# A change to a kernel

A Trainium2 kernel in raw Bass. Each change is traced through the code before it is run; then its result is given, and at the end why.

## The inputs

From the reference program:

~~~python
kernel_name = 'mk_decoder_preln_d1_seqx_r8_b2b85b'
~~~

The reference program's inputs, by name, type and shape:

~~~text
x: float32 [32, 56, 256]
ctx_2048: float32 [32, 1500, 256]
mask_BxS2_ik0: int32 [32, 1500]
L0_attn_W_kvd: float32 [256, 64]
L0_attn_b_kvd: float32 [64]
L0_attn_W_ku: float32 [64, 2048]
L0_attn_b_ku: float32 [2048]
L0_attn_W_vu: float32 [64, 2048]
L0_attn_b_vu: float32 [2048]
L0_attn_W_kr: float32 [64, 1024]
L0_attn_b_kr: float32 [1024]
L0_attn_W_qd: float32 [256, 192]
L0_attn_b_qd: float32 [192]
L0_attn_W_qu: float32 [192, 2048]
L0_attn_b_qu: float32 [2048]
L0_attn_W_qr: float32 [192, 1024]
L0_attn_b_qr: float32 [1024]
L0_attn_W_o: float32 [2048, 256]
L0_attn_b_o: float32 [256]
L0_xattn_Wq: float32 [256, 256]
L0_xattn_bq: float32 [256]
L0_xattn_Wk: float32 [256, 256]
L0_xattn_bk: float32 [256]
L0_xattn_Wv: float32 [256, 256]
L0_xattn_bv: float32 [256]
L0_xattn_Wo: float32 [256, 256]
L0_xattn_bo: float32 [256]
L0_xattn_ln_gamma: float32 [256]
L0_xattn_ln_beta: float32 [256]
L0_xattn_residual_scale: float32 []
L0_ffn_w_gating: float32 [2, 256, 1024]
L0_ffn_w_linear: float32 [1024, 256]
~~~

## The kernel

This version passes the check below. Parts that the changes do not touch are left out, as marked.

~~~python
from contextlib import ExitStack
import numpy as np
import concourse.bass as bass
from concourse import mybir
F32 = mybir.dt.float32
F32R = mybir.dt.float32r
BF16 = mybir.dt.bfloat16
FP8 = mybir.dt.float8e4
I32 = mybir.dt.int32
ACT = mybir.ActivationFunctionType
ALU = mybir.AluOpType
AX_X = mybir.AxisListType.X
P = 128
B, S, H = 32, 56, 256
KT = H // P
PAIRS = B // 2
T = 2 * S
SUP = 4
PPS = PAIRS // SUP
N = PPS * T
NH = 16
HD, RD, KVC, QC = 128, 64, 64, 192
HR = RD // 2
A_SCALE = 1.0 / float(np.sqrt(HD + RD))
QUADS = NH // 4
PPR = 2
ROUNDS = PAIRS // PPR
NR = PPR * T
UNITS = PPR * QUADS
# ... lines 30 to 32 left out
TILES = CL // TK
CHUNKS = 3
CK = CL // CHUNKS
# ... lines 36 to 46 left out
def build(nc, d, out):
    with ExitStack() as ctx:
        banks = ctx.enter_context(nc.psum_tensor("banks", [P, 8, 512], F32))
        bank = [banks[:, i, :] for i in range(8)]
        X = ctx.enter_context(nc.sbuf_tensor("X", [T, PAIRS, H], F32))
# ... lines 52 to 58 left out
    def sb(name, shape, dt=F32):
        return stack.enter_context(nc.sbuf_tensor(f"{tag}_{name}", shape, dt))
    def sem(name):
        return stack.enter_context(nc.semaphore(f"{tag}_{name}"))
# ... lines 63 to 70 left out
def norm_vector(nc, dve, n, rows):
# ... lines 72 to 76 left out
    dve.wait_ge(n["aggregated"], PAIRS)
    nc.vector.tensor_scalar(n["var"][:, :], n["mv"][:, :, 1], EPS, None, ALU.add).then_inc(n["var_ready"], 1)
    dve.wait_ge(n["sd_ready"], 1)
    nc.vector.reciprocal(n["rstd"][:, :], n["sd"][:, :]).then_inc(n["rstd_ready"], 1)
# ... lines 81 to 87 left out
def transpose_rows(nc, pe, XN, ident, bank, xn_ready, bank_read, turned):
    n = 0
    for s in range(SUP):
        pe.wait_ge(xn_ready, PPS * (s + 1))
        for kt in range(KT):
# ... lines 93 to 97 left out
            mm.then_inc(turned, 1)
            n += 1
def transpose_copies(nc, act, XT, bank, bank_read, turned):
    for n in range(SUP * KT):
        s, kt = n // KT, n % KT
        act.wait_ge(turned, n + 1)
        nc.scalar.activation(XT[:, kt, s * N:(s + 1) * N], bank[n % 4][:, 0:N], ACT.Copy).then_inc(bank_read, 1)
def latent_attention(nc, d, mem):
    bank, X, DL, ident, banks = mem
    with ExitStack() as stack:
        sb, sem = tools(nc, stack, "la")
        WD = sb("WD", [P, KT, H])
        bD = sb("bD", [P, 2])
        Aq = [[sb(f"Aq{i}{part}", [P, NH, P], F32R) for i in range(2)] for part in ("high", "low")]
        U = [sb(f"U{i}", [P, NH]) for i in range(2)]
        BQ = sb("BQ", [P, NH])
        CC = sb("CC", [T, NH])
        WKR = [sb(f"WKR{part}", [P, NH * RD], F32R) for part in ("high", "low")]
        AqS = [[sb(f"AqS{i}{part}", [P, NH * RD], F32R) for i in range(2)] for part in ("high", "low")]
        WKS = [sb(f"WKS{part}", [P, NH * RD], F32R) for part in ("high", "low")]
        BKR = sb("BKR", [P, NH // 2])
        BQS = sb("BQS", [P, NH // 2])
        BKS = sb("BKS", [P, NH // 2])
        WVO = sb("WVO", [P, NH // 2, H])
        OB = sb("OB", [T, H])
        COS = sb("COS", [P, S])
        SIN = sb("SIN", [P, S])
        MASK = sb("MASK", [T, T])
        XT = sb("XT", [P, KT, B * S])
# ... lines 127 to 129 left out
def fold_weights(nc, d, mem, la):
    bank, X, DL, ident, banks = mem
    XT, WD, bD, Aq, AqS, U, BQ, CC, WKR, WKS, BKR, BQS, BKS, WVO, OB, COS, SIN, MASK = la
    ATTN_LOADS = 16
    with ExitStack() as stack:
        sb, sem = tools(nc, stack, "fw")
# ... lines 136 to 154 left out
        xn_ready, turned, bank_read = sem("xn_ready"), sem("turned"), sem("bank_read")
# ... lines 156 to 158 left out
        with nc.Block() as block:
            @block.sync
            def _(sp):
# ... lines 162 to 172 left out
                sp.dma_start(bD[:, :], d["b_d"]).then_inc(attn_in, 16)
# ... lines 174 to 177 left out
                sp.dma_start(BKR[:, :], d["b_kr"]).then_inc(attn_in, 16)
                sp.dma_start(COS[:, :], d["cos"]).then_inc(attn_in, 16)
                sp.dma_start(SIN[:, :], d["sin"]).then_inc(attn_in, 16)
                sp.dma_start(MASK[:, :], d["mask_add"]).then_inc(attn_in, 16)
# ... lines 182 to 187 left out
                sp.dma_start(KRW[P - KVC:P, :], d["W_kr"]).then_inc(attn_in, 16)
                sp.wait_ge(attn_in, 16 * ATTN_LOADS)
            @block.gpsimd
            def _(pool):
# ... lines 192 to 196 left out
                nc.gpsimd.tensor_tensor(PROD[:, :], BQU[:, :], KUA[:, :, KVC], ALU.mult).then_inc(prod_ready, 1)
                nc.gpsimd.tensor_copy(BVB[:, :, :], BVU[:, :].unsqueeze(2).to_broadcast([P, NH, T])).then_inc(bvb_ready, 1)
                for i, (high, low, whole) in enumerate(((Aq[0][0], Aq[1][0], AW[0]), (Aq[0][1], Aq[1][1], AW[1]))):
                    pool.wait_ge(high_ready, i + 1)
                    nc.gpsimd.tensor_tensor(low[:, :, :], whole[:, :, :], high[:, :, :], ALU.subtract).then_inc(low_ready, 1)
                pool.wait_ge(high_ready, 3)
                nc.gpsimd.tensor_tensor(WKR[1][:, :], KRW[:, :], WKR[0][:, :], ALU.subtract).then_inc(low_ready, 1)
            @block.vector
            def _(dve):
# ... lines 206 to 210 left out
                for j in range(QUADS):
                    for i, rows in enumerate((P, QC - P)):
# ... lines 213 to 216 left out
                        nc.vector.tensor_copy(U[i][0:rows, 4 * j:4 * j + 4].rearrange("p (a b) -> p a b", b=2), a[:, :, :, KVC]).then_inc(qa_read, 1)
# ... lines 218 to 225 left out
                nc.vector.tensor_copy(CC[:, :], bank[6][0:T, 0:NH]).then_inc(small_read, 1)
                dve.wait_ge(small_done, 3)
                nc.vector.tensor_tensor(OB[:, :], bank[7][0:T, 0:H], BO[:, :], ALU.add).then_inc(small_read, 1)
            @block.scalar
            def _(act):
                norm_scalar(nc, act, n1)
                transpose_copies(nc, act, XT, bank, bank_read, turned)
                act.wait_ge(qa_read, 2 * QUADS)
                act.wait_ge(attn_in, 16 * ATTN_LOADS)
                for i in range(2):
                    nc.scalar.activation(Aq[0][i][:, :, :], AW[i][:, :, :], ACT.Copy).then_inc(high_ready, 1)
                nc.scalar.activation(WKR[0][:, :], KRW[:, :], ACT.Copy).then_inc(high_ready, 1)
                for part in range(2):
# ... lines 239 to 241 left out
                    for half in range(2):
                        other = slice((1 - half) * HR, (2 - half) * HR)
                        for i in range(2):
                            dst = AqS[part][i][:, :].rearrange("p (k b a r) -> p k b a r", b=2, a=2, r=HR)
                            for b in range(2):
                                cols = slice(b * RD + other.start, b * RD + other.stop)
                                nc.scalar.activation(dst[:, :, b, half, :], Aq[part][i][:, b::2, cols], ACT.Copy)
                        w = [t[part][:, :].rearrange("p (h a r) -> p h a r", a=2, r=HR) for t in (WKS, WKR)]
                        mm = nc.scalar.activation(w[0][:, :, half, :], w[1][:, :, 1 - half, :], ACT.Copy)
                mm.then_inc(swapped_ready, 1)
                for i in range(NH // 4):
                    act.wait_ge(vo_done, i + 1)
                    nc.scalar.activation(WVO[:, 2 * i:2 * i + 2, :],
                                         bank[i % 4][:, 0:2 * H].rearrange("p (a n) -> p a n", a=2), ACT.Copy).then_inc(vo_read, 1)
            @block.tensor
            def _(pe):
                pe.wait_ge(fold_in, 16 * 7)
                for j in range(QUADS):
                    for i, rows in enumerate((slice(0, P), slice(P, QC))):
                        if j:
                            pe.wait_ge(qa_read, 2 * j - 1 + i)
                        for q in range(4):
                            h = 4 * j + q
                            mm = nc.tensor.matmul(bank[4 + i][0:rows.stop - rows.start, q * (KVC + 1):(q + 1) * (KVC + 1)],
                                                  QUT[:, h, rows], KUA[:, h, :], start=True, stop=True)
                        mm.then_inc(qa_done, 1)
                for h in range(NH):
                    lo = (1 - h % 2) * RD
                    mm = nc.tensor.matmul(bank[6][lo:lo + KVC, h // 2:h // 2 + 1], KUA[:, h, 0:KVC], BQU[:, h:h + 1],
# ... lines 271 to 281 left out
                transpose_rows(nc, pe, XN, ident, bank, xn_ready, bank_read, turned)
                pe.wait_ge(bank_read, SUP * KT)
                for i in range(NH // 4):
                    for a in range(2):
                        for half in range(2):
                            h = 4 * i + 2 * a + half
                            mm = nc.tensor.matmul(bank[i % 4][half * KVC:(half + 1) * KVC, a * H:(a + 1) * H],
                                                  VUT[:, h, :], WO[:, h, :], start=True, stop=True)
                    mm.then_inc(vo_done, 1)
def latent_loop(nc, mem, la):
    bank, X, DL, ident, banks = mem
    XT, WD, bD, Aq, AqS, U, BQ, CC, WKR, WKS, BKR, BQS, BKS, WVO, OB, COS, SIN, MASK = la
    S_BANK, T_BANK, Z_BANK, O_BANK = 4, 5, 6, 7
    PER_SLOT = 5
    C_TILES, TURNED, CONSTS = 0, 2 + PER_SLOT, 3 + PER_SLOT
    TILES_ = 4 + PER_SLOT * UNITS
    READS = TILES_ - 2
    assert TILES_ % 4 == 0
    def place(k, kind):
        return 2 + PER_SLOT * k + kind + (2 if k else 0)
    query_at = {place(k, q): 2 * k + q for k in range(UNITS) for q in range(2)}
    with ExitStack() as stack:
        sb, sem = tools(nc, stack, "ll")
        C = [sb(f"C{i}", [P, NR]) for i in range(2)]
        CP = [[sb(f"C{i}{part}", [P, NR], F32R) for i in range(2)] for part in ("high", "low")]
        Q = [sb(f"Q{i}", [P, NH, NR]) for i in range(2)]
        K = [sb(f"K{i}", [P, NH, NR]) for i in range(2)]
        QR = [sb(f"QR{i}", [P, NR]) for i in range(2)]
# ... lines 310 to 316 stand in the diff
        PE_ = [sb(f"PE{i}", [T, 4, T]) for i in range(2)]
        SUM = [sb(f"SUM{i}", [T, 4]) for i in range(2)]
        RI = [sb(f"RI{i}", [T, 4]) for i in range(2)]
        PN = [sb(f"PN{i}", [T, 4, T]) for i in range(2)]
        PT = [sb(f"PT{i}", [T, 4, T]) for i in range(2)]
        ZZ = [sb(f"ZZ{i}", [P, NH // 2, T]) for i in range(2)]
        TO = [sb(f"TO{i}", [T, H]) for i in range(2)]
# ... lines 324 to 330 stand in the diff
            body(0, 0, True, False, False)
            body(1, 1, True, True, False)
            with eng.Fori(1, ROUNDS // 2) as i:
                body(i * 2, 0, True, True, True)
                body(i * 2 + 1, 1, True, True, True)
            body(ROUNDS, 0, False, True, True)
        def rope_rows(h):
            return slice(0, RD) if h % 2 == 0 else slice(RD, P)
        def latent_rows(h):
            return slice(RD, P) if h % 2 == 0 else slice(0, RD)
        def by_seq(table, rows):
            return table[rows, :].unsqueeze(1).to_broadcast([rows.stop - rows.start, NR // S, S])
        def seqs(ap):
            return ap.rearrange("p (b s) -> p b s", s=S)
        def heads(ap):
            return ap.rearrange("p (h t) -> p h t", h=4)
        with nc.Block() as block:
            @block.tensor
            def _(pe):
                def split_products(dst, stationary, moving, tiles):
                    for n, i in enumerate(tiles):
                        for a, c in ((0, 0), (0, 1), (1, 0)):
                            mm = nc.tensor.matmul(dst, stationary(a, i), moving(c, i), start=(n == 0 and a == c),
                                                  stop=(n == len(tiles) - 1 and a == 1))
                    return mm
                def await_bank(r, tile, first):
                    old, at = (r, tile - 4) if tile >= 4 else (r - 1, tile - 4 + TILES_)
# ... lines 358 to 364 stand in the diff
                        pe.wait_ge(abs_ready, old * NH + query_at[at] + 1)
                def project_latents(r, par, first):
                    for m in range(2):
                        await_bank(r, C_TILES + m, first)
                        for kt in range(KT):
                            mm = nc.tensor.matmul(bank[m][:, 0:NR], WD[:, kt, m * P:(m + 1) * P],
                                                  XT[:, kt, bass.ds(r * NR, NR)], start=(kt == 0), stop=(kt == KT - 1))
                        mm.then_inc(c_done, 1)
                def token_rows(r, par, first):
                    await_bank(r, TURNED, first)
                    for p in range(PPR):
                        mm = nc.tensor.transpose(bank[TURNED % 4][0:T, p * P:(p + 1) * P], C[1][:, p * T:(p + 1) * T], ident[:, :])
                    mm.then_inc(tile_done, 1)
                    await_bank(r, CONSTS, first)
                    for p in range(PPR):
                        for i in range(2):
                            mm = nc.tensor.matmul(bank[CONSTS % 4][0:T, p * NH:(p + 1) * NH], C[i][:, p * T:(p + 1) * T],
                                                  U[i][:, :], start=(i == 0), stop=(i == 1))
                    mm.then_inc(tile_done, 1)
                def tile(r, k, kind, first):
                    at = place(k, kind)
                    await_bank(r, at, first)
                    dst = bank[at % 4]
                    def latents(c, i):
                        return CP[c][i][:, :]
                    if kind < 2:
                        mm = split_products(dst[:, 0:NR], lambda a, i: Aq[a][i][:, 2 * k + kind, :], latents, (0, 1))
                    elif kind == 2:
                        mm = split_products(dst[:, 0:NR], lambda a, i: AqS[a][i][:, k * P:(k + 1) * P], latents, (0, 1))
                    else:
                        w = WKR if kind == 3 else WKS
                        mm = split_products(dst[:, 0:NR], lambda a, i: w[a][:, k * P:(k + 1) * P], latents, (1,))
                    mm.then_inc(tile_done, 1)
                def scores(par, u, k):
                    p, j = k // QUADS, k % QUADS
                    for q in range(4):
                        h = 4 * j + q
                        mm = nc.tensor.matmul(bank[S_BANK][0:T, q * T:(q + 1) * T], Q[1 - par][:, h, p * T:(p + 1) * T],
                                              K[1 - par][:, h, p * T:(p + 1) * T], start=True, stop=True)
                    mm.then_inc(s_done, 1)
                def transposes(u, k):
                    pe.wait_ge(pn_ready, u + 1)
                    for q in range(4):
                        mm = nc.tensor.transpose(bank[T_BANK][0:T, q * T:(q + 1) * T], PN[k % 2][:, q, :], ident[0:T, 0:T])
                    mm.then_inc(t_done, 1)
                def values(par, u, k):
                    pe.wait_ge(pt_ready, u + 1)
                    for half in range(2):
# ... lines 413 to 419 stand in the diff
                                              start=(m == 0), stop=(m == NH // 2 - 1))
                    mm.then_inc(o_done, 1)
                def round_(r, par, project, attend, older):
                    first = not attend
                    if project:
                        project_latents(r, par, first)
# ... lines 426 to 432 stand in the diff
                        if attend:
                            if before:
# ... lines 435 to 465 stand in the diff
                        pe.wait_ge(pt_ready, u)
                        transposes(u, UNITS - 1)
# ... lines 468 to 474 stand in the diff
                def probabilities(u, k):
                    act.wait_ge(nmax_ready, u + 1)
                    for q in range(4):
                        ex = nc.scalar.activation(PE_[k % 2][:, q, :], SC[k % 2][:, q, :], ACT.Exp,
                                                  bias=NM[k % 2][:, q:q + 1], scale=A_SCALE, accum_out=SUM[k % 2][:, q:q + 1])
                    ex.then_inc(exp_done, 1)
                def turned(u, k):
                    act.wait_ge(t_done, u + 1)
                    nc.scalar.activation(PT[k % 2][:, :, :], heads(bank[T_BANK][0:T, 0:4 * T]), ACT.Copy).then_inc(pt_ready, 1)
                def latent_half(r, par, k, q):
                    h = 2 * k + q
                    rows = latent_rows(h)
                    at = place(k, q)
                    act.wait_ge(tile_done, r * READS + at - 1)
# ... lines 489 to 517 stand in the diff
                        turned(u, UNITS - 1)
                rounds(act, round_)
            @block.vector
            def _(dve):
                def cosines(r, k, kind, dst, rows, bias):
                    at = place(k, kind)
                    dve.wait_ge(tile_done, r * READS + at - 1)
                    return nc.vector.scalar_tensor_tensor(out=seqs(dst), in0=seqs(bank[at % 4][rows, 0:NR]), scalar=bias[rows, :],
                                                          in1=by_seq(COS, rows), op0=ALU.add, op1=ALU.mult)
                def sines(r, k, kind, dst, bias):
                    at = place(k, kind)
# ... lines 529 to 543 stand in the diff
                    nc.vector.tensor_copy(ZZ[p][:, 2 * j:2 * j + 2, :], bank[Z_BANK][:, 0:2 * T].rearrange("p (a t) -> p a t", a=2)).then_inc(z_ready, 1)
                def residual(pair, p):
                    dve.wait_ge(o_done, pair + 1)
                    nc.vector.tensor_tensor(TO[p][:, :], bank[O_BANK][0:T, 0:H], OB[:, :], ALU.add).then_inc(o_read, 1)
                    dve.wait_ge(o_read, pair + 1)
# ... lines 549 to 597 stand in the diff
                        if q:
                            pool.wait_ge(rope_ready, before + 1)
                        rows = rope_rows(h)
# ... lines 601 to 633 stand in the diff
    with ExitStack() as stack:
        sb, sem = tools(nc, stack, "xa")
        WO = sb("WO", [P, KT, H])
        WK, WV = ([sb(f"{w}{part}", [P, KT, H], F32R) for part in ("high", "low")] for w in ("WK", "WV"))
        bq, bk, bv = (sb(b, [P, KT]) for b in ("bq", "bk", "bv"))
        BO = sb("BO", [T, H])
        RS = sb("RS", [T, 1])
        QT = [sb(f"QT{part}", [P, KT, B * S], F32R) for part in ("high", "low")]
        D8 = sb("D8", [P, HPT])
        D4 = sb("D4", [P, 4])
        SCL = sb("SCL", [TK, B * TILES])
        BIA = sb("BIA", [TK, B * TILES])
        xa = (WK, WV, WO, bk, bv, BO, RS, QT, D8, D4, SCL, BIA)
        cross_queries(nc, d, mem, xa, bq)
        cross_loop(nc, d, mem, xa)
def cross_queries(nc, d, mem, xa, bq):
    bank, X, DL, ident, banks = mem
    WK, WV, WO, bk, bv, BO, RS, QT, D8, D4, SCL, BIA = xa
    with ExitStack() as stack:
        sb, sem = tools(nc, stack, "xq")
        XN = sb("XN", [T, PAIRS, H])
        XT = sb("XT", [P, KT, B * S])
# ... lines 656 to 663 left out
        xn_ready, turned, bank_read = sem("xn_ready"), sem("turned"), sem("bank_read")
        q_done, q_high, q_read = sem("q_done"), sem("q_high"), sem("q_read")
        mask_step, rs_step, high_ready, low_ready = sem("mask_step"), sem("rs_step"), sem("high_ready"), sem("low_ready")
        with nc.Block() as block:
            @block.sync
            def _(sp):
# ... lines 670 to 673 left out
                sp.dma_start(MI[:, :], d["mask"]).then_inc(mask_in, 16)
                sp.wait_ge(w_in, 16 * 11)
            @block.vector
            def _(dve):
                norm_vector(nc, dve, n2, X)
                for g in range(PAIRS):
# ... lines 680 to 683 left out
                nc.vector.tensor_scalar(BO[:, :], BO0[:, :], RS[:, 0:1], None, ALU.mult).then_inc(rs_step, 1)
                for n in range(SUP * KT):
                    s, m = n // KT, n % KT
                    at = slice(s * N, (s + 1) * N)
                    dve.wait_ge(q_high, n + 1)
                    nc.vector.scalar_tensor_tensor(out=QT[1][:, m, at], in0=bank[4 + n % 4][:, 0:N], scalar=bq[:, m:m + 1],
                                                   in1=QT[0][:, m, at], op0=ALU.add, op1=ALU.subtract).then_inc(q_read, 1)
            @block.gpsimd
            def _(pool):
# ... lines 693 to 697 left out
                nc.gpsimd.tensor_scalar(SCL[:, :], AT[:, :], 1.0 / float(np.sqrt(XD)), None, ALU.mult).then_inc(mask_step, 1)
                nc.gpsimd.tensor_scalar(BIA[:, :], AT[:, :], CLIP, -CLIP, ALU.mult, ALU.add).then_inc(mask_step, 1)
                for i, (parts, whole) in enumerate(((WK, WK0), (WV, WV0))):
                    pool.wait_ge(high_ready, i + 1)
                    nc.gpsimd.tensor_tensor(parts[1][:, :, :], whole[:, :, :], parts[0][:, :, :], ALU.subtract).then_inc(low_ready, 1)
            @block.scalar
            def _(act):
                act.wait_ge(w_in, 16 * 11)
                for parts, whole in ((WK, WK0), (WV, WV0)):
                    nc.scalar.activation(parts[0][:, :, :], whole[:, :, :], ACT.Copy).then_inc(high_ready, 1)
                norm_scalar(nc, act, n2)
                transpose_copies(nc, act, XT, bank, bank_read, turned)
                for n in range(SUP * KT):
                    s, m = n // KT, n % KT
                    act.wait_ge(q_done, n + 1)
                    nc.scalar.activation(QT[0][:, m, s * N:(s + 1) * N], bank[4 + n % 4][:, 0:N], ACT.Identity,
                                         bias=bq[:, m:m + 1]).then_inc(q_high, 1)
# ... lines 715 to 727 left out
def cross_loop(nc, d, mem, xa):
    bank, X, DL, ident, banks = mem
    WK, WV, WO, bk, bv, BO, RS, QT, D8, D4, SCL, BIA = xa
    KV_BANK, O_BANK, D_BANK = (4, 5), 6, 7
# ... lines 732 to 734 left out
    with ExitStack() as stack:
        sb, sem = tools(nc, stack, "xl")
# ... lines 737 to 758 left out
        s_done, exp_done, clipped, summed = sem("s_done"), sem("exp_done"), sem("clipped"), sem("summed")
        pv_done, den_done, o_read, d_read, post = (sem(s) for s in ("pv_done", "den_done", "o_read", "d_read", "post"))
# ... lines 761 to 772 left out
        with nc.Block() as block:
            @block.sync
            def _(sp):
                def load(b):
                    return sp.dma_start(CTX[:, :, :], d["ctxT"][bass.ds(b, 1), :, :].rearrange("b (k p) n -> p (b k) n", p=P))
                def pair(g, first, last):
# ... lines 779 to 786 left out
            def _(pool):
                nc.gpsimd.memset(ONES[:, :], 1.0).then_inc(ones_ready, 1)
                def pair(g, first, last):
                    for j in range(2):
                        b = g * 2 + j
                        if not first:
                            pool.wait_ge(s_done, g * 2 * TILES - 2 * TILES + (j + 1) * TILES)
                            pool.wait_ge(exp_done, g * 2 * TILES - 2 * TILES + (j + 1) * TILES)
# ... lines 795 to 800 left out
                        at = bass.ds(g * 2 * TILES + j * TILES, TILES)
                        nc.gpsimd.tensor_copy(SCB[j][:, :], SCL[:, at])
                        nc.gpsimd.tensor_copy(BIB[j][:, :], BIA[:, at]).then_inc(mb_ready, 1)
                pairs(pool, pair)
            @block.tensor
            def _(pe):
# ... lines 807 to 826 left out
                def project(g):
# ... lines 828 to 837 left out
                def pair(g, first, last):
                    for j in range(2):
# ... lines 840 to 842 left out
                        before = not (first and j == 0)
# ... lines 844 to 859 left out
                        for t in range(TILES):
# ... lines 861 to 865 left out
                            if t >= 2 or before:
                                pe.wait_ge(exp_done, n - 1)
# ... lines 868 to 874 left out
                            mm.then_inc(s_done, 1)
                            if t >= LAG:
                                if t == LAG and before:
                                    pe.wait_ge(o_read, b)
# ... lines 879 to 888 left out
            def _(act):
                def high_piece(b, j, i):
                    return nc.scalar.activation(piece(CH[j], i), piece(CTX, i), ACT.Copy).then_inc(ctx_high, 1)
                def pair(g, first, last):
                    for j in range(2):
                        b = g * 2 + j
                        for i in range(KS):
                            c, m = i // KT, i % KT
                            act.wait_ge(k_done, b * KS + i + 1)
                            nc.scalar.activation(KH[:, m, c * CK:(c + 1) * CK], bank[KV_BANK[m]][:, 0:CK], ACT.Identity,
                                                 bias=bk[:, m:m + 1]).then_inc(kh_ready, 1)
                        act.wait_ge(mb_ready, b + 1)
                        for t in range(TILES):
                            n = g * 2 * TILES + j * TILES + t
                            act.wait_ge(v_done, n + 1)
                            nc.scalar.activation(V[t % PR][:, :], bank[KV_BANK[t % 2]][0:TK, 0:H], ACT.Copy).then_inc(v_ready, 1)
                            act.wait_ge(s_done, n + 1)
# ... lines 906 to 912 left out
                            nc.scalar.activation(PB[t % PR][:, :, :], banks[0:TK, sb0:sb0 + KT, 0:QW], ACT.Exp,
                                                 scale=SCB[j][:, t:t + 1], bias=BIB[j][:, t:t + 1]).then_inc(exp_done, 1)
# ... lines 915 to 924 left out
            def _(dve):
                def clip_and_sum(b, j, n, t):
                    dve.wait_ge(exp_done, n + 1)
                    pt = PB[t % PR][:, :, :]
                    nc.vector.tensor_scalar(pt, pt, E_HI, E_LO, ALU.min, ALU.max).then_inc(clipped, 1)
                    if t >= 1:
# ... lines 931 to 934 left out
                        nc.vector.tensor_tensor(ACC[j][:, :, :], prev[:, :, :], pt, ALU.add).then_inc(summed, 1)
                diag4 = D4[:, :].unsqueeze(2).to_broadcast([P, 4, S])
                def read_output(b):
# ... lines 938 to 941 left out
                    mm.then_inc(o_read, 1)
                def normalize_output(b, j):
# ... lines 944 to 947 left out
                    dve.wait_ge(o_read, b + 1)
                    nc.vector.tensor_reduce(OR[:, :, :], OM[:, :, :, :].rearrange("p k h s -> p k s h"), AX_X, ALU.add).then_inc(post, 1)
                    dve.wait_ge(d_read, b + 1)
                    nc.vector.tensor_reduce(DR[:, :, :], DM[:, :, :, :].rearrange("p k h s -> p k s h"), AX_X, ALU.add).then_inc(post, 1)
                    dve.wait_ge(post, b * POST + 2)
                    nc.vector.scalar_tensor_tensor(out=DE[:, :, :], in0=DR[:, :, :], scalar=1e-8, in1=DR[:, :, :],
                                                   op0=ALU.mult, op1=ALU.add).then_inc(post, 1)
                    dve.wait_ge(post, b * POST + 3)
                    nc.vector.reciprocal(RD_[:, :, :], DE[:, :, :]).then_inc(post, 1)
                    dve.wait_ge(post, b * POST + 4)
                    nc.vector.tensor_tensor(CR[:, :, :], OR[:, :, :], RD_[:, :, :], ALU.mult).then_inc(post, 1)
                    dve.wait_ge(post, b * POST + 5)
                    nc.vector.tensor_tensor(CN[:, :, j * S:(j + 1) * S], CR[:, :, :], bv[:, :].unsqueeze(2).to_broadcast([P, KT, S]),
                                            ALU.add).then_inc(cn_ready, 1)
                    nc.vector.tensor_scalar(RD_[:, 0, 0:1], CR[:, 0, 0:1], 0.0, None, ALU.mult).then_inc(post, 1)
                def read_delta(g):
                    dve.wait_ge(delta_done, g + 1)
                    nc.vector.scalar_tensor_tensor(out=DL[:, bass.ds(g, 1), :], in0=bank[D_BANK][0:T, 0:H].unsqueeze(1),
                                                   scalar=RS[:, 0:1], in1=BO[:, :].unsqueeze(1),
                                                   op0=ALU.mult, op1=ALU.add).then_inc(delta_ready, 1)
                def low_piece(b, j, i):
                    dve.wait_ge(ctx_high, b * KS + i + 1)
                    nc.vector.tensor_tensor(piece(CW[j], i), piece(CTX, i), piece(CH[j], i), ALU.subtract).then_inc(ctx_low, 1)
                def pair(g, first, last):
                    for j in range(2):
                        b = g * 2 + j
                        n0 = g * 2 * TILES + j * TILES
                        before = not (first and j == 0)
                        for i in range(KS):
# ... lines 977 to 981 left out
                            at = slice(c * CK, (c + 1) * CK)
                            nc.vector.scalar_tensor_tensor(out=KW[:, m, at], in0=bank[KV_BANK[m]][:, 0:CK], scalar=bk[:, m:m + 1],
                                                           in1=KH[:, m, at], op0=ALU.add, op1=ALU.subtract).then_inc(k_ready, 1)
# ... lines 985 to 1002 left out
def feed_forward(nc, d, mem, out):
    bank, X, DL, ident, banks = mem
    with ExitStack() as stack:
        sb, sem = tools(nc, stack, "ff")
# ... lines 1007 to 1012 left out
        with ExitStack() as inner:
# ... lines 1014 to 1022 left out
            turned, bank_read, id_ready = semi("turned"), semi("bank_read"), semi("id_ready")
            wq_half, wq_step = semi("wq_half"), semi("wq_step")
            with nc.Block() as block:
# ... lines 1026 to 1034 left out
                def _(act):
                    act.wait_ge(w_in, 64)
                    nc.scalar.activation(IDB[:, :], ident[:, :], ACT.Copy).then_inc(id_ready, 1)
                    norm_scalar(nc, act, nd)
                    norm_scalar(nc, act, n3)
                    for i, (src, _dst, n) in enumerate(parts):
                        if i:
                            act.wait_ge(wq_step, 4)
                        nc.scalar.activation(HF[:, 0:n], src[:, 0:n], ACT.Copy, scale=0.5, saturate=False).then_inc(wq_half, 1)
                    for n in range(SUP * KT):
                        s, kt = n // KT, n % KT
                        act.wait_ge(turned, n + 1)
# ... lines 1047 to 1079 left out
                def _(pe):
                    pe.wait_ge(id_ready, 1)
                    n = 0
                    for s in range(SUP):
                        pe.wait_ge(xq_ready, PPS * (s + 1))
                        for kt in range(KT):
                            if n >= 4:
                                pe.wait_ge(bank_read, n - 3)
                            dst = bank[n % 4][:, 0:N // 2].bitcast(BF16)
# ... lines 1089 to 1207 left out
def kernel(**inputs):
# ... lines 1209 to 1213 left out
    def heads(w):
        return w.T.reshape(NH, HD, -1).transpose(1, 0, 2)
# ... lines 1216 to 1242 left out
~~~

## The check

Each version is built for the chip and then run in the instruction-level simulator with its race detector on. The run must end, and the outputs must be finite and agree with the reference within bounds. A version can fail by a data race, a semaphore race, a deadlock, NaN or inf, wrong values, a read of memory that it has not written, or a refusal by the build. The simulator fills memory that was never written with NaN and refuses most reads of bytes that still belong to an earlier tile. The race detector takes semaphore waits and drains, with what follows from them, as order. Queue order serves between TensorE's matmuls and transposes, except in the row-tile case below; on another engine it does not order a compute instruction's write after an earlier compute instruction's read, whatever the distance. It also counts as data races, when nothing orders them, two engines on one PSUM bank and 32-partition quadrant, reads included; two matmuls from different row tiles of one tiling mode into one bank and quadrant; and two Pool instructions in which different Q7 cores both read or both write the same 16 partitions, the cores being counted from each operand's start partition. A wait on an engine's compute instruction covers its earlier compute instructions. Most reads of SBUF or PSUM bytes last written under another tensor's name are refused, padding included.

## Change 1, to the kernel above

~~~diff
--- before.py
+++ after.py
@@ -310,7 +310,8 @@
         KR = [sb(f"KR{i}", [P, NR]) for i in range(2)]
         KV = [sb(f"KV{i}", [T, PPR, KVC]) for i in range(2)]
         CQ = [sb(f"CQ{i}", [T, PPR, NH]) for i in range(2)]
-        CM = [sb(f"CM{i}", [T, 4, T]) for i in range(2)]
+        CQS = [sb(f"CQS{i}", [T, PPR, NH]) for i in range(2)]
+        MC = [sb(f"MC{i}", [T, 4]) for i in range(2)]
         SC = [sb(f"SC{i}", [T, 4, T]) for i in range(2)]
         MX = [sb(f"MX{i}", [T, 4]) for i in range(2)]
         NM = [sb(f"NM{i}", [T, 4]) for i in range(2)]
@@ -324,7 +325,7 @@
         c_done, c_read, c_low = sem("c_done"), sem("c_read"), sem("c_low")
         tile_done, tile_read = sem("tile_done"), sem("tile_read")
         abs_ready, kabs_ready, rope_ready = sem("abs_ready"), sem("kabs_ready"), sem("rope_ready")
-        cm_ready, s_done, s_masked, max_ready, nmax_ready = (sem(s) for s in ("cm_ready", "s_done", "s_masked", "max_ready", "nmax_ready"))
+        cqs_ready, mc_ready, s_done, s_masked, max_ready, nmax_ready = (sem(s) for s in ("cqs_ready", "mc_ready", "s_done", "s_masked", "max_ready", "nmax_ready"))
         exp_done, rsum_ready, pn_ready, t_done, pt_ready = (sem(s) for s in ("exp_done", "rsum_ready", "pn_ready", "t_done", "pt_ready"))
         z_done, z_ready, o_done, o_read, x_added = (sem(s) for s in ("z_done", "z_ready", "o_done", "o_read", "x_added"))
         def rounds(eng, body):
@@ -358,7 +359,8 @@
                     if first and tile < 4:
                         return
                     if at < 2:
-                        pe.wait_ge(c_read, old * 4 + 2 * at + 2)
+                        pe.wait_ge(c_read, old * 4 + at + 3)
+                        pe.wait_ge(c_low, old * 2 + at + 1)
                         return
                     pe.wait_ge(tile_read, old * READS + at - 1)
                     if at in query_at:
@@ -413,7 +415,7 @@
                         mm = nc.tensor.matmul(bank[Z_BANK][half * KVC:(half + 1) * KVC, 0:2 * T],
                                               KV[par][:, k // QUADS, :], PT[k % 2][:, half::2, :], start=True, stop=True)
                     mm.then_inc(z_done, 1)
-                def output(pair, u, p):
+                def output(u, p):
                     pe.wait_ge(z_ready, u + 1)
                     for m in range(NH // 2):
                         mm = nc.tensor.matmul(bank[O_BANK][0:T, 0:H], ZZ[p][:, m, :], WVO[:, m, :],
@@ -426,7 +428,7 @@
                     if attend:
                         pe.wait_ge(rope_ready, r * 2 * NH)
                         pe.wait_ge(abs_ready, r * NH)
-                        pe.wait_ge(kabs_ready, r * 2)
+                        pe.wait_ge(kabs_ready, r * 4)
                     for k in range(UNITS):
                         u = (r - 1) * UNITS + k
                         before = attend and (k >= 1 or older)
@@ -435,31 +437,30 @@
                                 pe.wait_ge(s_masked, u)
                             scores(par, u, k)
                         if k == 0 and project:
-                            pe.wait_ge(c_read, r * 4 + 4)
+                            pe.wait_ge(c_read, r * 4 + 2)
                             pe.wait_ge(c_low, r * 2 + 2)
                         if k == 1 and project:
+                            pe.wait_ge(c_read, r * 4 + 4)
                             token_rows(r, par, first)
-                        if attend and (k >= 2 or older) and (k - 2) % QUADS == QUADS - 1:
-                            p = ((k - 2) // QUADS) % 2
-                            pair = (r - 1) * PPR + (k - 2) // QUADS
-                            if older:
-                                pe.wait_ge(o_read, pair)
-                            output(pair, u - 2, p)
                         if project:
                             tile(r, k, 0, first)
+                            tile(r, k, 1, first)
                         if before:
                             if k >= 2 or older:
                                 pe.wait_ge(pt_ready, u - 1)
                             transposes(u - 1, k - 1)
+                        if attend and (k >= 2 or older) and (k - 2) % QUADS == QUADS - 1:
+                            if older:
+                                pe.wait_ge(o_read, (r - 1) * PPR + (k - 2) // QUADS)
+                            output(u - 2, ((k - 2) // QUADS) % 2)
                         if project:
-                            tile(r, k, 1, first)
                             tile(r, k, 2, first)
+                            tile(r, k, 3, first)
                         if before:
                             if k >= 2 or older:
                                 pe.wait_ge(z_ready, u - 1)
                             values((1 - par) if k >= 1 else par, u - 1, (k - 1) % UNITS)
                         if project:
-                            tile(r, k, 3, first)
                             tile(r, k, 4, first)
                     if not project:
                         u = ROUNDS * UNITS - 1
@@ -468,7 +469,7 @@
                         pe.wait_ge(z_ready, u)
                         values(1 - par, u, UNITS - 1)
                         pe.wait_ge(o_read, PAIRS - 1)
-                        output(PAIRS - 1, u, (PAIRS - 1) % 2)
+                        output(u, (PAIRS - 1) % 2)
                 rounds(pe, round_)
             @block.scalar
             def _(act):
@@ -489,29 +490,29 @@
                     nc.scalar.activation(Q[par][rows, h, :], bank[at % 4][rows, 0:NR], ACT.Identity, bias=BQ[rows, h:h + 1]).then_inc(abs_ready, 1)
                 def round_(r, par, project, attend, older):
                     if project:
-                        for m in range(2):
-                            act.wait_ge(c_done, r * 2 + m + 1)
-                            for dst in (C[m], CP[0][m]):
-                                nc.scalar.activation(dst[:, :], bank[m][:, 0:NR], ACT.Identity, bias=bD[:, m:m + 1]).then_inc(c_read, 1)
+                        for n, dst in enumerate((CP[0], C)):
+                            for m in range(2):
+                                if n == 0:
+                                    act.wait_ge(c_done, r * 2 + m + 1)
+                                nc.scalar.activation(dst[m][:, :], bank[m][:, 0:NR], ACT.Identity, bias=bD[:, m:m + 1]).then_inc(c_read, 1)
                     for k in range(UNITS):
                         u = (r - 1) * UNITS + k
+                        if project:
+                            if k % 2 == 0:
+                                act.wait_ge(c_read, r * 4 + 4)
+                                b, a = (k // 2) % 2, k // 4
+                                nc.scalar.activation(K[par][latent_rows(b), 8 * a + b:8 * a + 8:2, :],
+                                                     C[1][P - KVC:P, :].unsqueeze(1).to_broadcast([KVC, 4, NR]), ACT.Copy).then_inc(kabs_ready, 1)
+                            latent_half(r, par, k, 0)
+                            latent_half(r, par, k, 1)
+                        if attend and (k >= 1 or older):
+                            if k >= 3 or older:
+                                act.wait_ge(z_done, u - 2)
+                            turned(u - 1, k - 1)
                         if attend:
                             if k >= 2 or older:
                                 act.wait_ge(pn_ready, u - 1)
                             probabilities(u, k)
-                        if project:
-                            if k == 0:
-                                act.wait_ge(c_read, r * 4 + 4)
-                                kv = C[1][P - KVC:P, :].unsqueeze(1).to_broadcast([KVC, NH // 2, NR])
-                                for b in range(2):
-                                    nc.scalar.activation(K[par][latent_rows(b), b::2, :], kv, ACT.Copy).then_inc(kabs_ready, 1)
-                            latent_half(r, par, k, 0)
-                        if attend and (k >= 1 or older):
-                            if k >= 3 or older:
-                                act.wait_ge(z_done, u - 2)
-                            turned(u - 1, k - 1)
-                        if project:
-                            latent_half(r, par, k, 1)
                     if not project:
                         u = ROUNDS * UNITS - 1
                         act.wait_ge(z_done, u - 1)
@@ -529,15 +530,25 @@
                     dve.wait_ge(tile_done, r * READS + at - 1)
                     nc.vector.scalar_tensor_tensor(out=seqs(dst), in0=seqs(bank[at % 4][:, 0:NR]), scalar=bias[:, k:k + 1],
                                                    in1=by_seq(SIN, slice(0, P)), op0=ALU.add, op1=ALU.mult).then_inc(tile_read, 1)
-                def mask_and_max(u, k):
-                    i = k % 2
+                def mask(u, k):
                     dve.wait_ge(s_done, u + 1)
-                    dve.wait_ge(cm_ready, u + 1)
-                    nc.vector.tensor_tensor(SC[i][:, :, :], heads(bank[S_BANK][0:T, 0:4 * T]), CM[i][:, :, :], ALU.add).then_inc(s_masked, 1)
+                    nc.vector.tensor_tensor(SC[k % 2][:, :, :], heads(bank[S_BANK][0:T, 0:4 * T]),
+                                            MASK[:, :].unsqueeze(1).to_broadcast([T, 4, T]), ALU.add).then_inc(s_masked, 1)
+                def maximum(u, k):
                     dve.wait_ge(s_masked, u + 1)
-                    nc.vector.tensor_reduce(MX[i][:, :], SC[i][:, :, :], AX_X, ALU.max).then_inc(max_ready, 1)
+                    nc.vector.tensor_reduce(MX[k % 2][:, :], SC[k % 2][:, :, :], AX_X, ALU.max).then_inc(max_ready, 1)
+                def full_maximum(par, u, k):
+                    p, j = k // QUADS, k % QUADS
                     dve.wait_ge(max_ready, u + 1)
-                    nc.vector.tensor_scalar(NM[i][:, :], MX[i][:, :], -A_SCALE, None, ALU.mult).then_inc(nmax_ready, 1)
+                    nc.vector.tensor_tensor(MC[k % 2][:, :], MX[k % 2][:, :], CQ[1 - par][:, p, 4 * j:4 * j + 4], ALU.add).then_inc(mc_ready, 1)
+                def exp_offset(par, u, k):
+                    p, j = k // QUADS, k % QUADS
+                    dve.wait_ge(mc_ready, u + 1)
+                    nc.vector.scalar_tensor_tensor(out=NM[k % 2][:, :], in0=MC[k % 2][:, :], scalar=-A_SCALE,
+                                                   in1=CQS[1 - par][:, p, 4 * j:4 * j + 4], op0=ALU.mult, op1=ALU.add).then_inc(nmax_ready, 1)
+                def reciprocals(u, k):
+                    dve.wait_ge(exp_done, u + 1)
+                    nc.vector.reciprocal(RI[k % 2][:, :], SUM[k % 2][:, :]).then_inc(rsum_ready, 1)
                 def take_values(u, k):
                     p, j = (k // QUADS) % 2, k % QUADS
                     dve.wait_ge(z_done, u + 1)
@@ -549,49 +560,66 @@
                     xg = X[:, bass.ds(pair, 1), :]
                     nc.vector.tensor_tensor(xg, xg, TO[p][:, :].unsqueeze(1), ALU.add).then_inc(x_added, 1)
                 def round_(r, par, project, attend, older):
+                    if project:
+                        for m in range(2):
+                            dve.wait_ge(c_read, r * 4 + m + 1)
+                            nc.vector.scalar_tensor_tensor(out=CP[1][m][:, :], in0=bank[m][:, 0:NR], scalar=bD[:, m:m + 1],
+                                                           in1=CP[0][m][:, :], op0=ALU.add, op1=ALU.subtract).then_inc(c_low, 1)
                     for k in range(UNITS):
                         u = (r - 1) * UNITS + k
+                        before = attend and (k >= 1 or older)
+                        if before:
+                            reciprocals(u - 1, k - 1)
                         if attend:
-                            if k >= 2 or older:
-                                dve.wait_ge(exp_done, u - 1)
-                            mask_and_max(u, k)
+                            mask(u, k)
+                        if project and k == 1:
+                            dve.wait_ge(tile_done, r * READS + TURNED - 1)
+                            nc.vector.tensor_copy(KV[par][:, :, :], bank[TURNED % 4][0:T, 0:PPR * P].rearrange("t (p c) -> t p c", p=PPR)[:, :, P - KVC:P]).then_inc(tile_read, 1)
+                            dve.wait_ge(tile_done, r * READS + CONSTS - 1)
+                            nc.vector.tensor_tensor(CQ[par][:, :, :], bank[CONSTS % 4][0:T, 0:PPR * NH].rearrange("t (p h) -> t p h", p=PPR),
+                                                    CC[:, :].unsqueeze(1).to_broadcast([T, PPR, NH]), ALU.add).then_inc(tile_read, 1)
+                        h = 2 * k
+                        if project:
+                            cosines(r, k, 0, Q[par][rope_rows(h), h, :], rope_rows(h), BQ[:, h:h + 1]).then_inc(tile_read, 1)
+                        if attend:
+                            maximum(u, k)
                         if project:
                             if k == 1:
-                                dve.wait_ge(tile_done, r * READS + TURNED - 1)
-                                nc.vector.tensor_copy(KV[par][:, :, :], bank[TURNED % 4][0:T, 0:PPR * P].rearrange("t (p c) -> t p c", p=PPR)[:, :, P - KVC:P]).then_inc(tile_read, 1)
-                                dve.wait_ge(tile_done, r * READS + CONSTS - 1)
-                                nc.vector.tensor_tensor(CQ[par][:, :, :], bank[CONSTS % 4][0:T, 0:PPR * NH].rearrange("t (p h) -> t p h", p=PPR),
-                                                        CC[:, :].unsqueeze(1).to_broadcast([T, PPR, NH]), ALU.add).then_inc(tile_read, 1)
-                            for q in range(2):
-                                h = 2 * k + q
-                                cosines(r, k, q, Q[par][rope_rows(h), h, :], rope_rows(h), BQ[:, h:h + 1]).then_inc(tile_read, 1)
+                                dve.wait_ge(tile_read, r * READS + CONSTS - 1)
+                                nc.vector.tensor_scalar(CQS[par][:, :, :], CQ[par][:, :, :], A_SCALE, None, ALU.mult).then_inc(cqs_ready, 1)
+                            cosines(r, k, 1, Q[par][rope_rows(h + 1), h + 1, :], rope_rows(h + 1), BQ[:, h + 1:h + 2]).then_inc(tile_read, 1)
+                        if attend:
+                            full_maximum(par, u, k)
+                        if project:
                             if k >= 2 or attend:
                                 dve.wait_ge(rope_ready, r * 2 * NH + 4 * (k - 1))
                             sines(r, k, 2, QR[k % 2][:, :], BQS)
                         if attend:
-                            dve.wait_ge(exp_done, u + 1)
-                            nc.vector.reciprocal(RI[k % 2][:, :], SUM[k % 2][:, :]).then_inc(rsum_ready, 1)
+                            if k == 0:
+                                dve.wait_ge(cqs_ready, r)
+                            exp_offset(par, u, k)
                         if attend and (k >= 2 or older) and (k - 2) % QUADS == QUADS - 1:
                             residual((r - 1) * PPR + (k - 2) // QUADS, ((k - 2) // QUADS) % 2)
                         if project:
                             for q in range(2):
-                                h = 2 * k + q
-                                mm = cosines(r, k, 3, K[par][rope_rows(h), h, :], rope_rows(h), BKR[:, k:k + 1])
+                                mm = cosines(r, k, 3, K[par][rope_rows(h + q), h + q, :], rope_rows(h + q), BKR[:, k:k + 1])
                             mm.then_inc(tile_read, 1)
+                        if before:
+                            take_values(u - 1, k - 1)
+                        if project:
                             sines(r, k, 4, KR[k % 2][:, :], BKS)
-                        if attend and (k >= 1 or older):
-                            take_values(u - 1, k - 1)
                     if not project:
                         u = ROUNDS * UNITS - 1
+                        reciprocals(u, UNITS - 1)
                         take_values(u, UNITS - 1)
                         residual(PAIRS - 1, (PAIRS - 1) % 2)
                 rounds(dve, round_)
             @block.gpsimd
             def _(pool):
-                def constants(par, u, k):
-                    p, j = k // QUADS, k % QUADS
-                    nc.gpsimd.tensor_tensor(CM[k % 2][:, :, :], CQ[1 - par][:, p, 4 * j:4 * j + 4].unsqueeze(2).to_broadcast([T, 4, T]),
-                                            MASK[:, :].unsqueeze(1).to_broadcast([T, 4, T]), ALU.add).then_inc(cm_ready, 1)
+                def probabilities(u, k):
+                    pool.wait_ge(rsum_ready, u + 1)
+                    nc.gpsimd.tensor_tensor(PN[k % 2][:, :, :], PE_[k % 2][:, :, :], RI[k % 2][:, :].unsqueeze(2).to_broadcast([T, 4, T]),
+                                            ALU.mult).then_inc(pn_ready, 1)
                 def add_sines(dst, k, src, before):
                     for q in range(2):
                         h = 2 * k + q
@@ -601,33 +629,20 @@
                         nc.gpsimd.tensor_tensor(dst[rows, h, :], dst[rows, h, :], src[k % 2][rows, :], ALU.add).then_inc(rope_ready, 1)
                     pool.wait_ge(rope_ready, before + 2)
                 def round_(r, par, project, attend, older):
-                    if attend:
-                        pool.wait_ge(tile_read, (r - 1) * READS + CONSTS - 1)
-                        if older:
-                            pool.wait_ge(s_masked, (r - 1) * UNITS - 1)
-                        constants(par, (r - 1) * UNITS, 0)
-                    if project:
-                        for m in range(2):
-                            pool.wait_ge(c_read, r * 4 + 2 * m + 2)
-                            nc.gpsimd.tensor_tensor(CP[1][m][:, :], C[m][:, :], CP[0][m][:, :], ALU.subtract).then_inc(c_low, 1)
                     for k in range(UNITS):
                         u = (r - 1) * UNITS + k
+                        if attend and (k >= 1 or older):
+                            if k >= 3 or older:
+                                pool.wait_ge(t_done, u - 2)
+                            probabilities(u - 1, k - 1)
                         if project:
                             pool.wait_ge(tile_read, r * READS + place(k, 2) - 1)
                             add_sines(Q[par], k, QR, r * 2 * NH + 4 * k)
-                        if attend:
-                            pool.wait_ge(rsum_ready, u + 1)
-                            if k >= 2 or older:
-                                pool.wait_ge(t_done, u - 1)
-                            nc.gpsimd.tensor_tensor(PN[k % 2][:, :, :], PE_[k % 2][:, :, :], RI[k % 2][:, :].unsqueeze(2).to_broadcast([T, 4, T]),
-                                                    ALU.mult).then_inc(pn_ready, 1)
-                            if k + 1 < UNITS:
-                                if k >= 1 or older:
-                                    pool.wait_ge(s_masked, u)
-                                constants(par, u + 1, k + 1)
-                        if project:
                             pool.wait_ge(tile_read, r * READS + place(k, 4) - 1)
                             add_sines(K[par], k, KR, r * 2 * NH + 4 * k + 2)
+                    if not project:
+                        pool.wait_ge(t_done, ROUNDS * UNITS - 2)
+                        probabilities(ROUNDS * UNITS - 1, UNITS - 1)
                 rounds(pool, round_)
 def cross_attention(nc, d, mem):
     bank, X, DL, ident, banks = mem
~~~

### Trace

1. Hunks in order.
- Buffers: `CM` is removed; `CQS` [T,2,16] and `MC` [T,4] are added.
- Semaphores: `cm_ready` becomes `cqs_ready` and `mc_ready`.
- `await_bank`, banks 0/1: new `c_read` count, added `c_low` wait.
- `output` loses an argument.
- `kabs_ready` target is r*4.
- PE round: `c_read` waits are split; tiles, transposes, output and values are reordered.
- ACT round: order is CP[0][0], CP[0][1], C[0], C[1]; the K copy comes in four pieces; the exp goes last in each slot.
- DVE: mask, maximum, full_maximum, exp_offset and reciprocals are split.
- DVE round: `CP[1]` is now formed from PSUM banks 0/1; reciprocals lag one unit; the `exp_done` wait before the mask is removed.
- Pool: `constants` and the CP[1] subtraction are removed; PN lags one unit.

2. Constants: QUADS=4, UNITS=8, ROUNDS=8, NR=224, TURNED=7, CONSTS=8, TILES_=44, READS=42. place(0,·)=2..6, place(1,·)=9..13, place(7,·)=39..43.

3. `c_read` counts. In round r, ACT increments as follows: r*4+1 is CP[0][0] (bank 0), +2 is CP[0][1] (bank 1), +3 is C[0] (bank 0), +4 is C[1] (bank 1). The PE reuses bank `at` after `old*4+at+3` and `c_low old*2+at+1`. These are the last ACT read and the DVE read of that bank. Tiles need CP only: `c_read r*4+2` and `c_low r*2+2`. `token_rows` needs C and waits `r*4+4`. All the counts fit.

4. New PSUM reader of banks 0/1. Do two engines meet on one bank and quadrant?
- ACT loop, n=1: `nc.scalar.activation(dst[m][:, :], bank[m][:, 0:NR], ...)` with `dst = C`. The only wait inside is under `if n == 0`.
- DVE: `dve.wait_ge(c_read, r * 4 + m + 1)`, then `scalar_tensor_tensor(out=CP[1][m], in0=bank[m][:, 0:NR], ...)`.

Round 0, m=0: DVE is released at `c_read`=1, after ACT's first read of bank 0. ACT goes on with read 2 (bank 1, after `c_done`≥2) and then read 3 (bank 0 into C[0]). No `c_low` wait stands before read 3, so DVE's read does not come before it. DVE waits only for 1, not 3, so ACT's read 3 does not come before DVE's read either.

5. Is there an indirect chain for step 4? ACT's `c_done r*2+2` comes from the PE's `project_latents`. In round 0 its `await_bank` returns at once (`first and tile < 4`). In later rounds it waits on tiles 40 and 41 of round r-1. Neither route passes through this round's DVE read. In the other direction, DVE's first instruction of round 0 has no earlier wait in the block. For m=1, DVE waits `c_read`≥2 and reads bank 1, while ACT's read 4 of bank 1 follows read 3 with no wait. Both engines read all 128 partitions, columns 0:224, so all four quadrants are shared. The Trainium skill, "PSUM — Partial Sum Buffer", states that a ScalarE read with a VectorE read on one bank and quadrant collides. The check also counts reads against reads. In the old code the low part came from SBUF on Pool, so ACT was the only reader. The two pairs (bank 0: DVE with ACT read 3; bank 1: DVE with ACT read 4) are unordered in round 0, on every schedule.

6. Does the build refuse anything earlier?
- The CP[1] instruction has one PSUM tensor input, an SBUF pointer scalar `bD[:, m:m+1]`, and `in1=CP[0][m]` from partition 0. It writes F32R, with the same form as the printed `QT[1]` line.
- `exp_offset` has MC and CQS both starting at partition 0, with shapes [112,4].
- The K copy: k=0,2,4,6 give (b,a)=(0,0),(1,0),(0,1),(1,1). The slices are 0:8:2, 1:8:2, 8:16:2 and 9:16:2, four heads each, matching the broadcast [64,4,224]. All 16 heads are covered with four increments per round, which agrees with `r * 4`.
- Space: CM (2×1792 B) goes; CQS (2×128 B) and MC (2×16 B) come. One semaphore is added net. Nothing points to a refusal.

7. Query tiles are also read by two engines. Tile 2 (bank 2): ACT's `latent_half` reads `latent_rows(h)`, and DVE's `cosines` reads `rope_rows(h)`. One is partitions 0:64 and the other 64:128, so the quadrants are disjoint.

8. Is there a deadlock before or after the race? Round 0 (project only), PE k=0:
- Tiles 2 and 3 are free.
- Tile 4 (bank 0) needs `c_read`≥3 and `c_low`≥1, and tile 5 needs 4 and 2. ACT and DVE supply these at their start.
- Tile 6 needs `tile_read`≥1 and `abs_ready`≥1, which follow `tile_done`≥1.

DVE k=1 waits `tile_done`≥6 and 7 (tiles 7 and 8). It increments `tile_read` to 6 and 7, then cosines brings it to 8. The CQS wait is for 7, which is met. The increments stay in tile order.

Round 1, k=1, u=1:
- PE `transposes(0)` waits `pn_ready`≥1.
- Pool gives it after `rsum_ready`≥1.
- DVE `reciprocals(0)` opens its k=1 slot and needs `exp_done`≥1.
- ACT's exp ends its k=0 slot and needs `nmax_ready`≥1.
- DVE's `exp_offset` at k=0 comes after sines on tile 4, which the PE issued in k=0.

Pool reaches its k=1 slot after `tile_read` of tile 6. The chain points backwards only, so it does not cycle.

9. Removed wait `dve.wait_ge(exp_done, u - 1)`. `mask(u)` overwrites SC[k%2], last read by exp u-2. `reciprocals(u-1)` just before it waits `exp_done`≥u, which covers that read. NM and SUM are handled similarly: exp u waits `pn_ready`≥u-1, which follows `rsum_ready` of u-2, so SUM and PE_ are free. RI[(u-1)%2] was last read by Pool at u-3. Exp u-1 waited `pn_ready`≥u-2, and `reciprocals(u-1)` waits on that exp, so RI is free too.

10. Same-engine reuse of MX and MC. `maximum(u)` writes the MX that `full_maximum(u-2)` read. DVE's wait `mc_ready`≥u-1 in `exp_offset(u-2)` orders it. MC's reader `exp_offset(u-2)` is covered through `exp_done`. CQS[1-par] is read after `cqs_ready`≥r; round r-1 made increment number r. With k=0 and `older`, index `k-1`=-1 gives k%2=1. In `take_values` it gives p=(-1//4)%2=1 and j=3, which is unit 7.

11. Values. Before: exp(A·(s+mask+cq) − A·max(s+mask+cq)), where cq is constant along the row and cancels. Now: NM = −A·(MX+CQ) + A·CQ = −A·MX up to rounding, applied to s+mask. This is the same softmax, and rounding cancels in the normalisation.

12. Last round (r=8, no projection). Pool waits `t_done`≥62 and runs `probabilities(63, 7)`; PN[1] was last read by transposes 61, count 62. DVE's `reciprocals(63)` precedes `take_values(63)`. `pn_ready` reaches 64 for the PE's `transposes(63)`. The tail closes.

13. Weighing. The build appears legal, the counts agree, no wait cycle was found and the arithmetic is unchanged. One fault is certain whatever the timing. In round 0, DVE's new read of `bank[m][:, 0:NR]` after `c_read`≥m+1 is unordered against ACT's second read of the same bank into `C[m]`. It comes among the first instructions of `latent_loop`. The forecast is a PSUM bank conflict reported as a data race.

Verdict before the run: it fails with a data race (chance of passing: 4 in 100).

### Result

The version failed with a data race.

~~~text
PsumBankConflict: PSUM bank conflict (core 0): Activation READ(banks) and the earlier DVE READ(banks) both use PSUM bank 0, partitions 0-31, and nothing orders them: the earlier instruction is DVE instruction #81 and engine Activation is only synchronized with DVE instructions through #80.
Prior Instruction I-3024 : DVE TensorScalarPtr wait:S[ll_c_read]>=1 out=[dt.float32r@ll_C0low_set:[[224, 128], [1, 224]]] in=[dt.float32@banks_set:[[4096, 128], [1, 224]], dt.float32@la_bD_set:[[2, 128], [1, 1]], dt.float32r@ll_C0high_set:[[224, 128], [1, 224]]] op0=AluOpType.add reverse0=False op1=AluOpType.subtract reverse1=False apply_transpose=False is_tensor_scalar_addr=False is_scalar_tensor_tensor=True is_tensor_tensor_scan=False negate_second_output=False  update:S[ll_c_low]++1
Current Instruction I-2412 : ACT Activation out=[dt.float32@ll_C0_set:[[224, 128], [1, 224]]] in=[dt.float32@banks_set:[[4096, 128], [1, 224]], dt.float32@la_bD_set:[[2, 128], [1, 1]], 1, 0] func=ActivationFunctionType.Identity  update:S[ll_c_read]++1
~~~

## Trying a fix

Steps 4, 5 and 13 found this fault: DVE instruction #81 reads bank 0 after `ll_c_read`>=1, while Activation, synchronized only through #80, reads bank 0 again into `ll_C0`. The `C` pass needs a `c_low` wait, for bank 1 as well.

~~~diff
--- before.py
+++ after.py
@@ -495,4 +495,6 @@
                                 if n == 0:
                                     act.wait_ge(c_done, r * 2 + m + 1)
+                                else:
+                                    act.wait_ge(c_low, r * 2 + m + 1)
                                 nc.scalar.activation(dst[m][:, :], bank[m][:, 0:NR], ACT.Identity, bias=bD[:, m:m + 1]).then_inc(c_read, 1)
                     for k in range(UNITS):
~~~

The new wait puts ACT's read into `C[m]` after DVE's read of `bank[m]`, whose own `c_read` wait puts it after ACT's read into `CP[0][m]`. DVE needs only counts r*4+1 and r*4+2, both made before the waits, so no cycle forms; later rounds start DVE from work ACT has already served. Counts and space stay. The remaining risk is a second fault in the reordered slots that the early stop hid, though the other reuses traced appear covered. Chance of passing: 88 in 100.

The patched version passed the check.

The run confirms that the added wait, made once for each bank in each round, orders both banks and that no second fault shows in the simulator; the patched version was not run on a chip. It cures the fault and keeps the change. Given up is ACT's freedom to start its `C` reads before DVE has finished with that bank. Another place was DVE's own wait, raised to `r * 4 + m + 3`, which would hold the low parts until after the `C` reads.

## Why change 1 failed

The rule is in the check and in the Trainium skill, "PSUM — Partial Sum Buffer": two engines may not use one bank and quadrant at once, reads against reads included. Before the change Pool formed `CP[1]` from `C[m]` in SBUF, so ACT was the only reader of these projections in PSUM. On a chip the fault does harm when the reads overlap: that page reports a collision error and mostly wrong data for the readers.

The trace in hindsight. Step 4 decided it: DVE is released at `c_read` 1 and nothing holds ACT's third read. Step 5 excluded an indirect chain and named the bank 1 pair, which the repair also orders. Step 8 took Pool's tile waits from printed lines; step 6 formed no space total and rested on the change in size, a fall of 3,296 bytes per partition. The passing run settles that the build accepts the new operands and the space, and it supports steps 8 to 12 in the simulator only.

To carry over. When a change moves a read from an SBUF copy to the PSUM bank itself on another engine, list every access to that bank and quadrant by each engine and find a wait, or a chain of waits, that orders each pair on two different engines, since a wait on only the first of one engine's two reads leaves the second unordered.
